# A change to a kernel

A Trainium2 kernel in raw Bass. Each change is traced through the code before it is run; then its result is given, and at the end why.

## The inputs

From the reference program:

~~~python
kernel_name = 'mk_macaron_d1_jaxref_r8_ad4abf'
_drawn_inputs = setup_inputs
def setup_inputs(seed: int=0):
    np.random.seed(seed)
    _w = jnp.asarray
    def _L0_attn_setup():
        import jax, jax.numpy as jnp
        import numpy as np
        B, N, D = (4, 512, 128)
        EPS = 1e-05
        key = jax.random.key(seed)
        kx, kq, kk, kv, ka, kg, ko = jax.random.split(key, 7)
        s = D ** (-0.5)
        return {'x': jax.random.normal(kx, (B, N, D), dtype=jnp.float32), 'gamma': jnp.ones((D,), dtype=jnp.float32), 'wq': jax.random.normal(kq, (D, D), dtype=jnp.float32) * s, 'wk': jax.random.normal(kk, (D, D), dtype=jnp.float32) * s, 'wv': jax.random.normal(kv, (D, D), dtype=jnp.float32) * s, 'wa': jax.random.normal(ka, (D, 2 * D), dtype=jnp.float32) * s, 'wg': jax.random.normal(kg, (D, D), dtype=jnp.float32) * s, 'wo': jax.random.normal(ko, (D, D), dtype=jnp.float32) * s}
    _L0_attn_in = _L0_attn_setup()
    def _L0_ffn_setup():
        import jax, jax.numpy as jnp
        import numpy as np
        B, S, D, E, H = (2, 128, 128, 16, 256)
        TOP_K = 2
        TEMP = 1.0
        key = jax.random.key(seed)
        ks = jax.random.split(key, 4)
        sc_d = 1.0 / np.sqrt(D)
        sc_h = 1.0 / np.sqrt(H)
        return {'x': jax.random.normal(ks[0], (B, S, D), dtype=jnp.float32), 'Wr': jax.random.normal(ks[1], (D, E), dtype=jnp.float32) * sc_d, 'br': jnp.zeros((E,), dtype=jnp.float32), 'W1': jax.random.normal(ks[2], (E, D, H), dtype=jnp.float32) * sc_d, 'b1': jnp.zeros((E, H), dtype=jnp.float32), 'W2': jax.random.normal(ks[3], (E, H, D), dtype=jnp.float32) * sc_h, 'b2': jnp.zeros((E, D), dtype=jnp.float32)}
    _L0_ffn_in = _L0_ffn_setup()
    _d = {'L0_attn_x': _L0_attn_in['x'], 'L0_attn_gamma': _L0_attn_in['gamma'], 'L0_attn_wq': _L0_attn_in['wq'], 'L0_attn_wk': _L0_attn_in['wk'], 'L0_attn_wv': _L0_attn_in['wv'], 'L0_attn_wa': _L0_attn_in['wa'], 'L0_attn_wg': _L0_attn_in['wg'], 'L0_attn_wo': _L0_attn_in['wo'], 'L0_ffn_Wr': _L0_ffn_in['Wr'], 'L0_ffn_br': _L0_ffn_in['br'], 'L0_ffn_W1': _L0_ffn_in['W1'], 'L0_ffn_b1': _L0_ffn_in['b1'], 'L0_ffn_W2': _L0_ffn_in['W2'], 'L0_ffn_b2': _L0_ffn_in['b2']}
    _x0 = _d['L0_attn_x']
    _d['L0_attn_x'] = jax.random.normal(jax.random.fold_in(jax.random.key(seed), 1), (32, 256, 128), dtype=_x0.dtype)
    del _x0
    return _d
def setup_inputs(seed=0):
    import zlib
    import numpy as np
    out = dict(_drawn_inputs(seed))
    spreads = {'L0_attn_gamma': (1.0, 0.2),
     'L0_ffn_br': (0.0, 0.1),
     'L0_ffn_b1': (0.0, 0.1),
     'L0_ffn_b2': (0.0, 0.1)}
    factors = {}
    for name, (base, spread) in spreads.items():
        noise = np.random.default_rng([zlib.crc32(name.encode()), seed]).standard_normal(out[name].shape)
        drawn = base * np.exp(spread * noise) if base else spread * noise
        out[name] = jnp.asarray(drawn.astype(out[name].dtype))
    for name, factor in factors.items():
        out[name] = (out[name] * factor).astype(out[name].dtype)
    return out
~~~

## The kernel

This version passes the check below. Parts that the changes do not touch are left out, as marked.

~~~python
import concourse.bass as bass
from concourse import mybir
from contextlib import ExitStack
P = 128
D = 128
B, N = 32, 256
E, H = 16, 256
G = 4
T = B * N // G // P
C = N // T
BG = B // G
NT = 2 * T + E
NP = NT // 2
SLOTS = 4
XBUF = 3
EPS = 1e-5
TINY = 1e-18
ORDER = [("N", (0, 0), None), ("R", 0, 0), ("K", 0, 0, 0), ("W", 0, 0), ("B0", 0, 0), ("N", (0, 1), None),
         ("P", 0, 0, 0), ("B", 0, 0, 0), ("R", 0, 1), ("B", 0, 0, 1), ("K", 0, 1, 0), ("W", 0, 1), ("B0", 0, 1),
         ("N", (0, 2), None), ("B", 0, 1, 0), ("N", (0, 3), None), ("R", 0, 2), ("E", 0, 0, 0, 0, 24),
         ("P", 0, 1, 0), ("G", 0, 0, 0, 4), ("K", 0, 2, 0), ("W", 0, 2), ("C", 0, 0, 0, 3), ("C", 0, 0, 3, 4),
         ("S", 0), ("B", 0, 1, 1), ("E", 0, 1, 0, 0, 24), ("N", None, 0), ("B0", 0, 2), ("R", 0, 3), ("P", 0, 2, 0),
         ("B", 0, 2, 0), ("T", 0), ("A0", 0), ("K", 0, 3, 0), ("W", 0, 3), ("B", 0, 2, 1), ("A", 0), ("I", 0),
         ("C", 0, 1, 0, 1), ("A1", 0), ("B0", 0, 3), ("G", 0, 1, 0, 2), ("C", 0, 1, 1, 2), ("E", 0, 2, 0, 0, 24),
         ("A2", 0), ("C", 0, 1, 2, 4), ("A3", 0), ("S", 1), ("C", 0, 2, 0, 1), ("N", (1, 0), 1), ("R", 1, 0),
         ("T", 1), ("A0", 1), ("P", 0, 3, 0), ("G", 0, 1, 2, 4), ("B", 0, 3, 0), ("C", 0, 2, 1, 2), ("K", 1, 0, 0),
         ("W", 1, 0), ("B", 0, 3, 1), ("G", 0, 2, 0, 4), ("A", 1), ("C", 0, 2, 2, 3), ("C", 0, 2, 3, 4), ("S", 2),
         ("I", 1), ("P", 1, 0, 0), ("A1", 1), ("E", 0, 3, 0, 0, 24), ("B0", 1, 0), ("G", 0, 3, 0, 4), ("A2", 1),
         ("B", 1, 0, 0), ("A3", 1), ("N", (1, 1), 2), ("R", 1, 1), ("B", 1, 0, 1), ("C", 0, 3, 0, 2), ("T", 2),
         ("A0", 2), ("K", 1, 1, 0), ("W", 1, 1), ("A", 2), ("C", 0, 3, 2, 3), ("P", 1, 1, 0), ("I", 2),
         ("C", 0, 3, 3, 4), ("S", 3), ("A1", 2), ("A2", 2), ("G", 1, 0, 0, 1), ("E", 1, 0, 0, 0, 24), ("A3", 2),
         ("N", (1, 2), 3), ("B0", 1, 1), ("R", 1, 2), ("T", 3), ("A0", 3), ("B", 1, 1, 0), ("G", 1, 0, 1, 4),
         ("K", 1, 2, 0), ("W", 1, 2), ("A", 3), ("C", 1, 0, 0, 2), ("I", 3), ("C", 1, 0, 2, 3), ("A1", 3), ("A2", 3),
         ("P", 1, 2, 0), ("C", 1, 0, 3, 4), ("G", 1, 1, 0, 4), ("B", 1, 1, 1), ("E", 1, 1, 0, 0, 24), ("P", 1, 3, 0),
         ("A3", 3), ("N", (1, 3), None), ("E", 1, 2, 0, 0, 4), ("B0", 1, 2), ("B", 1, 2, 0), ("R", 1, 3),
         ("E", 1, 2, 0, 4, 8), ("K", 1, 3, 0), ("E", 1, 2, 0, 8, 24), ("K", 1, 3, 1), ("W", 1, 3), ("B", 1, 2, 1),
         ("C", 1, 1, 0, 3), ("P", 1, 3, 1), ("C", 1, 1, 3, 4), ("E", 1, 3, 0, 0, 20), ("B0", 1, 3),
         ("G", 1, 2, 0, 4), ("E", 1, 3, 1, 0, 12), ("C", 1, 2, 0, 3), ("C", 1, 2, 3, 4), ("B", 1, 3, 0),
         ("B", 1, 3, 1), ("C", 1, 3, 0, 2), ("C", 1, 3, 2, 3), ("G", 1, 3, 0, 3), ("G", 1, 3, 3, 4),
         ("C", 1, 3, 3, 4)]
HALVED = ((1, 3),)
SLOT = {(f, g, 0): g for f in range(2) for g in range(G)}
SLOT.update({(f, g, 1): (g + 1) % G for f, g in HALVED})
TILES = {(f, g, h): (T * 3 // 4, T // 4)[h] if (f, g) in HALVED else T for f, g, h in SLOT}
def build(nc, x, gamma, wq, wk, wv, wa, wg, wo, wr, br, w1, b1, w2, b2, out):
    f32, bf16, i32, u32 = mybir.dt.float32, mybir.dt.bfloat16, mybir.dt.int32, mybir.dt.uint32
    ALU = mybir.AluOpType
    ACT = mybir.ActivationFunctionType
    AX = mybir.AxisListType
    ds = bass.ds
    add, sub, mult = ALU.add, ALU.subtract, ALU.mult
    x_v = x.rearrange("(g b) (c l) d -> g (b c) l d", g=G, l=T)
    out_v = out.rearrange("(g b) (c l) d -> g (b c) l d", g=G, l=T)
    rows_in = [nc.dram_tensor(f"rows_in{i}", (NT * P, D), f32, kind="Internal").ap() for i in range(G)]
    rows_out = [nc.dram_tensor(f"rows_out{i}", (NT * P, D), f32, kind="Internal").ap() for i in range(G)]
    up_weights = nc.dram_tensor("up_weights", (E, D, H + 2), f32, kind="Internal").ap()
    kind_no = {}
    turned = {}
    biases = {}
    routes, attended, projected = {}, {}, {}
    psum_before = {}
    pairs_by = {}
    pairs_at = {}
    ranks_by = {}
    gathers = []
    seen, last, pairs = {}, None, 0
    for st in ORDER:
        if st[0] == "E":
            pairs_at[st] = pairs
            pairs += st[5] - st[4]
            pairs_by[st[1:4]] = pairs
        if st[0] == "G" and st[1:3] not in gathers:
            gathers.append(st[1:3])
        ranks_by[st] = seen.get("K", 0)
        turned[st] = seen.get("B0", 0)
        biases[st] = seen.get("B", 0)
        routes[st] = seen.get("R", 0)
        attended[st], projected[st] = seen.get("A", 0), seen.get("A3", 0)
        kind_no[st] = seen.get(st[0], 0)
        seen[st[0]] = kind_no[st] + 1
        psum_before[st] = last
        if st[0] in ("R", "T", "A", "E", "A3"):
            last = st
    def rows_put(f, g, half):
        if half == 1:
            return XBUF + HALVED.index((f, g)), 16 * 2 * TILES[f, g, 1]
        rn = kind_no[("R", f, g)]
        return rn % XBUF, 16 * 2 * sum(TILES[st[1], st[2], 0] for st in kind_no if st[0] == "R"
                                       and kind_no[st] <= rn and kind_no[st] % XBUF == rn % XBUF)
    with ExitStack() as ctx:
        def sb(name, shape, dt):
            return ctx.enter_context(nc.sbuf_tensor(name, shape, dt))
        def sem(name):
            return ctx.enter_context(nc.semaphore(name))
        X = sb("X", [P, G, T, D], f32)
        XL = sb("XL", [P, XBUF, T, D], f32)
        WUP = sb("WUP", [P, SLOTS, 2, H + 2], f32)
        W2 = sb("W2", [P, E * H], f32)
        B2 = sb("B2", [P, 2, 4 * D], f32)
        CT = sb("CT", [P, 2 * P], f32)
        WA = sb("WA", [P, 6, D], f32)
        WO = sb("WO", [P, D], f32)
        WR = sb("WR", [P, E], f32)
        BR = sb("BR", [P, E], f32)
        GM = sb("GM", [P, 1], f32)
        GS = sb("GS", [P, 1], f32)
        ident = sb("ident", [P, P], f32)
        onesf = sb("onesf", [P, E], f32)
        before = sb("before", [P, P], bf16)
        ones = sb("ones", [P, P], bf16)
        iota_f = sb("iota_f", [P, NT], f32)
        keep = sb("keep", [P, E, T + 1], f32)
        IDX = sb("IDX", [P, G, T, 2], u32)
        WGT = sb("WGT", [P, G, 2, T], f32)
        TE2 = sb("TE2", [1, G, NP], i32)
        TE4 = sb("TE4", [1, G, NP // 2], i32)
        stats = sb("stats", [P, 2 * T, 6], f32)
        m2 = sb("m2", [P, 2 * T], f32)
        df = sb("df", [P, 2 * T], f32)
        var = sb("var", [P, 2 * T], f32)
        vh = sb("vh", [P, 2 * T], f32)
        rs = sb("rs", [P, 2 * T], f32)
        na = sb("na", [P, 2 * T], f32)
        nb = sb("nb", [P, 2 * T], f32)
        XT = sb("XT", [P, T * D], f32)
        LG = sb("LG", [P, T, E], f32)
        MX = sb("MX", [P, T, 8], f32)
        IX = sb("IX", [P, T, 8], u32)
        IXF = sb("IXF", [P, T, 2], f32)
        gap = sb("gap", [P, T], f32)
        gexp = sb("gexp", [P, T], f32)
        den = sb("den", [P, T], f32)
        mask = sb("mask", [P, T, E], bf16)
        cnt = sb("cnt", [P, E, T + 1], f32)
        off = sb("off", [P, E, T + 1], f32)
        nte = sb("nte", [P, E], f32)
        cum = sb("cum", [P, E], f32)
        basee = sb("basee", [P, E], f32)
        pos = sb("pos", [P, T, E], f32)
        rowf = sb("rowf", [P, T, 2], f32)
        tef = sb("tef", [1, NT], f32)
        tep = sb("tep", [1, NP], f32)
        xs = sb("xs", [P, 2, 4, D], f32)
        xsT = sb("xsT", [P, 2, 2 * P], f32)
        hidT = sb("hidT", [P, 2, 4 * P], f32)
        eo = sb("eo", [P, 2, 4, D], f32)
        got = sb("got", [P, T, 2, D], f32)
        kv = sb("kv", [P, T * P], f32)
        cr = sb("cr", [P, T, P], f32)
        ci = sb("ci", [P, T, P], f32)
        qg = sb("qg", [P, T * P], f32)
        S = sb("S", [P, 4 * T * P], f32)
        scratch = sb("scratch", [P, 512 + NT * E], f32)
        W = T * P
        tmp = [S[:, i * W:(i + 1) * W] for i in range(4)]
        XN = kv[:].rearrange("p (l d) -> p l d", l=T)
        def spans(buf, rows, count):
            return buf.rearrange("p (f j c) -> p f j c", f=rows, j=count)
        span2, span4 = spans(S[:, 0:2 * W], 4, T // 2), spans(S[:, 2 * W:3 * W], 4, T // 4)
        span8, span16 = spans(scratch[:, 0:1024], 4, T // 8), spans(XT[:, 0:4 * P], 4, 1)
        before2 = spans(S[:, 3 * W:4 * W], 2, T // 2)
        Y = XT[:, 0:4 * P].rearrange("p (f b c) -> p f b c", f=4, b=BG)
        zeros = kv[:]
        iota_i = S[:, 0:NT].bitcast(i32)
        ones_sq = S[:, 1024:1024 + P]
        comb = LG[:].rearrange("p t e -> p (t e)")
        hot = scratch[:, 0:512].rearrange("p (k t e) -> p k t e", k=2, t=T)
        sel = scratch[:, 512:1024].rearrange("p (k t e) -> p k t e", k=2, t=T)
        tcmp = scratch[0:1, 512:512 + NT * E].rearrange("p (t e) -> p t e", t=NT)
        ps = [ctx.enter_context(nc.psum_tensor(f"bank{i}", [P, 512], f32)) for i in range(8)]
        x_in = [sem(f"x_in{g}") for g in range(G)]
        zeroed = [sem(f"zeroed{i}") for i in range(G)]
        w_in, down_in, up_put = sem("w_in"), sem("down_in"), sem("up_put")
        bias_in, bias_clear = sem("bias_in"), sem("bias_clear")
        consts, zero_ready = sem("consts"), sem("zero_ready")
        comb_ready, ct_ps, ct_sb, bias_ps, biased = sem("comb_ready"), sem("ct_ps"), sem("ct_sb"), sem("bias_ps"), sem("biased")
        dve_chain, pool_chain = sem("dve_chain"), sem("pool_chain")
        rank_read, x_added, gs_ready = sem("rank_read"), sem("x_added"), sem("gs_ready")
        xl_ready, xt_ps, xt_sb, logits_ps = sem("xl_ready"), sem("xt_ps"), sem("xt_sb"), sem("logits_ps")
        gap_ready, gap_exp, mask_ready, rank_ps, rows_ready = (sem("gap_ready"), sem("gap_exp"), sem("mask_ready"),
                                                             sem("rank_ps"), sem("rows_ready"))
        experts_ready = sem("experts_ready")
        scattered = [sem(f"scattered{i}") for i in range(XBUF + len(HALVED))]
        logits_read = sem("logits_read")
        norm_ready, xn_ready_act = sem("norm_ready"), sem("xn_ready_act")
        xs_in = [sem(f"xs_in{i}") for i in range(2)]
        eo_out = [sem(f"eo_out{i}") for i in range(2)]
        up_in = [sem(f"up_in{i}") for i in range(SLOTS)]
        xsT_ps, xsT_sb, hid_ps, hid_sb = sem("xsT_ps"), sem("xsT_sb"), sem("hid_ps"), sem("hid_sb")
        eo_ps, eo_sb = sem("eo_ps"), sem("eo_sb")
        got_in = [sem(f"got_in{i}") for i in range(4)]
        combined = sem("combined")
        xn_ready, xnT_ps, xnT_sb = sem("xn_ready"), sem("xnT_ps"), sem("xnT_sb")
        proj_ps, proj_act, proj_dve = sem("proj_ps"), sem("proj_act"), sem("proj_dve")
        r2_ready, r_ready, log_ready, inv_ready = sem("r2_ready"), sem("r_ready"), sem("log_ready"), sem("inv_ready")
        m_ready = sem("m_ready")
        y_ready, wo_ps, stored = sem("y_ready"), sem("wo_ps"), sem("stored")
        block = ctx.enter_context(nc.Block())
        small_weights, down_weights, up_parts = 9 * 16, 2 * 16, 3 * 16
        @block.sync
        def _(sp):
            sp.dma_start(X[:, 0, :, :], x_v[0]).then_inc(x_in[0], 16)
            sp.dma_start(WR[:], wr).then_inc(w_in, 16)
            sp.dma_start(BR[:], br.partition_broadcast(P)).then_inc(w_in, 16)
            sp.dma_start(GM[:], gamma.rearrange("(d o) -> d o", o=1)).then_inc(w_in, 16)
            for i, w in enumerate((wq, wg, wk, wv)):
                sp.dma_start(WA[:, i, :], w).then_inc(w_in, 16)
            sp.dma_start(WA[:, 4:6, :], wa.rearrange("d (a c) -> d a c", a=2)).then_inc(w_in, 16)
            sp.dma_start(WO[:], wo).then_inc(w_in, 16)
            sp.dma_start(up_weights[:, :, 0:H], w1).then_inc(up_put, 16)
            for c in range(2):
                sp.dma_start(up_weights[:, :, H + c:H + c + 1],
                             b1[:, c * P:(c + 1) * P].rearrange("e (p o) -> e p o", o=1),
                             allow_slow_non_contiguous=True).then_inc(up_put, 16)
            sp.dma_start(X[:, 1, :, :], x_v[1]).then_inc(x_in[1], 16)
            sp.wait_ge(zero_ready, 1)
            for g in range(G):
                for i in range(NT // T):
                    sp.dma_start(rows_in[g][i * P * T:(i + 1) * P * T, :].rearrange("(p t) d -> p (t d)", p=P),
                                 zeros).then_inc(zeroed[g], 16)
                if g == 0:
                    for c in range(2):
                        sp.dma_start(W2[:].rearrange("h (e c o) -> h e c o", e=E, c=2)[:, :, c, :],
                                     w2.rearrange("e (c h) o -> c h e o", c=2)[c]).then_inc(down_in, 16)
                    sp.wait_ge(bias_clear, 1)
                    for t in range(8):
                        sp.dma_start(B2[t * E:(t + 1) * E, t // 4, t % 4 * D:(t % 4 + 1) * D], b2).then_inc(bias_in, 16)
                if g + 2 < G:
                    sp.dma_start(X[:, g + 2, :, :], x_v[g + 2]).then_inc(x_in[g + 2], 16)
            sp.wait_ge(up_put, up_parts)
            def experts(at, f, g, half, lo, hi):
                slot = SLOT[f, g, half]
                def load_rows(d, old=True):
                    if old:
                        sp.wait_ge(xsT_ps, at - 2 + d * 2)
                def load_weights(d, v, old=True):
                    words = sp.value_load(TE4[0:1, slot, ds(d + lo // 2, 1)], min_val=0, max_val=E ** 4 - 1)
                    for h in range(2):
                        u = 2 * v + h
                        if old:
                            sp.wait_ge(hid_sb, at + (h - 3) + d * 2)
                        for a in range(2):
                            e = (words // E ** (2 * h + a)) % E if 2 * h + a < 3 else words // E ** 3
                            sp.dma_start(WUP[:, u, a, :],
                                         up_weights[ds(e, 1), :, :].rearrange("o d h -> (o d) h")).then_inc(up_in[u], 16)
                def rows(d, v):
                    sp.dma_start(xs[:, v, :, :],
                                 rows_in[slot][ds((d + lo // 2) * 4 * P, 4 * P), :].rearrange("(q p) d -> p q d", p=P)).then_inc(xs_in[v], 16)
                sp.wait_ge(experts_ready, kind_no[("K", f, g, half)] + 1)
                load_weights(0, 0, at > 0)
                which, count = rows_put(f, g, half)
                sp.wait_ge(scattered[which], count)
                for d in range(2):
                    load_rows(d, at > 0)
                    rows(d, d)
                load_weights(1, 1, at > 0)
                if hi - lo > SLOTS:
                    with sp.Fori(1, (hi - lo) // SLOTS) as q:
                        for v in range(2):
                            load_rows(q * 2 + v)
                            rows(q * 2 + v, v)
                            load_weights(q * 2 + v, v)
            waiting = []
            for st in ORDER:
                if st[0] == "E":
                    experts(pairs_at[st], *st[1:])
                    for cn, g in waiting:
                        sp.wait_ge(combined, 4 * (cn + 1))
                        sp.dma_start(out_v[g], X[:, g, :, :]).then_inc(stored, 16)
                    waiting = []
                if st[0] == "C" and st[1] == 1 and st[4] == 4:
                    waiting.append((gathers.index(st[1:3]), st[2]))
            for cn, g in waiting:
                for i in range(4):
                    sp.wait_ge(combined, 4 * cn + i + 1)
                    quarter = slice(i * T // 4, (i + 1) * T // 4)
                    sp.dma_start(out_v[g][:, quarter, :], X[:, g, quarter, :]).then_inc(stored, 16)
            sp.wait_ge(stored, 16 * (G + 3 * len(waiting)))
            for u in range(2):
                sp.wait_ge(eo_out[u], 16 * (pairs // SLOTS))
        @block.gpsimd
        def _(pool):
            chain = [0]
            def link(ins):
                chain[0] += 1
                ins.then_inc(pool_chain, 1)
                pool.wait_ge(pool_chain, chain[0])
            pool.memset(zeros, 0.0).then_inc(zero_ready, 1)
            pool.memset(ones[:], 1.0)
            pool.memset(onesf[:], 1.0)
            link(pool.memset(ones_sq, 1.0))
            pool.affine_select(out=ident[:], in_=ones_sq, compare_op=ALU.is_equal, fill=0.0, base=0,
                               pattern=[[-1, P]], channel_multiplier=1)
            pool.affine_select(out=before[:], in_=ones_sq, compare_op=ALU.is_gt, fill=0.0, base=0,
                               pattern=[[1, P]], channel_multiplier=-1)
            link(pool.iota(iota_i, [[1, NT]], base=0, channel_multiplier=0))
            link(pool.memset(keep[:], 1.0))
            pool.memset(keep[:, :, 0:1], 0.0)
            pool.tensor_copy(iota_f[:], iota_i).then_inc(consts, 1)
            pool.memset(B2[:], 0.0).then_inc(bias_clear, 1)
            def scatter(n, f, g, half):
                slot, tiles = SLOT[f, g, half], TILES[f, g, half]
                b, (which, _) = kind_no[("R", f, g)] % XBUF, rows_put(f, g, half)
                pool.wait_ge(rows_ready, n + 1)
                pool.wait_ge(zeroed[slot], 16 * (NT // T))
                for j in range(T - tiles if half else 0, T if half else tiles):
                    for k in range(2):
                        pool.indirect_dma_start(rows_in[slot], bass.IndirectOffsetOnAxis(IDX[:, g, j, k:k + 1], 0),
                                                XL[:, b, j, :], None).then_inc(scattered[which], 16)
            def gather(n, f, g, lo, hi):
                half = lo * T // 4 // TILES[f, g, 0]
                rows = (2 * TILES[f, g, half] + E) * P
                for u in range(2):
                    pool.wait_ge(eo_out[u], 16 * (pairs_by[f, g, half] // SLOTS))
                for j in range(lo * T // 4, hi * T // 4):
                    if n > 0 and j % 4 == 0:
                        pool.wait_ge(combined, (n - 1) * 4 + j // 4 + 1)
                    for k in range(2):
                        pool.indirect_dma_start(got[:, j, k, :], None, rows_out[SLOT[f, g, half]][0:rows, :],
                                                bass.IndirectOffsetOnAxis(IDX[:, g, j, k:k + 1], 0)).then_inc(got_in[j // 4], 16)
            for st in ORDER:
                if st[0] == "P":
                    scatter(kind_no[("K",) + st[1:]], *st[1:])
                if st[0] == "G":
                    gather(gathers.index(st[1:3]), *st[1:])
        @block.scalar
        def _(act):
            def normalize(normed, g):
                act.wait_ge(norm_ready, normed)
                for j in range(T // 2, T):
                    ins = act.activation(XN[:, j, :], X[:, g, j, :], ACT.Identity,
                                         scale=rs[:, T + j:T + j + 1], bias=nb[:, T + j:T + j + 1])
                    if j % 4 == 3:
                        ins.then_inc(xn_ready_act, 1)
            def route(n):
                for i in range(4):
                    act.wait_ge(xt_ps, 4 * n + i + 1)
                    act.activation(XT[:, i * 512:(i + 1) * 512], ps[i][:], ACT.Copy).then_inc(xt_sb, 1)
            def weigh(n):
                act.wait_ge(gap_ready, n + 1)
                act.activation(gexp[:], gap[:], ACT.Exp).then_inc(gap_exp, 1)
            def turn_comb(n):
                if n > 0:
                    act.wait_ge(bias_ps, 4 * n)
                act.wait_ge(ct_ps, n + 1)
                act.activation(CT[:], ps[4][:, 0:2 * P], ACT.Copy).then_inc(ct_sb, 1)
            def experts(at, f, g, half, lo, hi):
                pairs = hi - lo
                def gelu(m, v, u):
                    act.wait_ge(hid_ps, at + m + 1)
                    for k in range(4):
                        ins = act.activation(hidT[:, v, k * P:(k + 1) * P], ps[2 + v][:, k * P:(k + 1) * P], ACT.Gelu,
                                             bias=WUP[:, u, k // 2, H + k % 2:H + k % 2 + 1])
                    ins.then_inc(hid_sb, 1)
                def move_eo(m, u, q=None):
                    act.wait_ge(eo_ps, at + m + 1)
                    if q is not None and u % 2 == 0:
                        act.wait_ge(eo_out[u // 2], 16 * (at // SLOTS + q))
                    act.activation(eo[:, u // 2, u % 2 * 2:u % 2 * 2 + 2, :].rearrange("p a b -> p (a b)"),
                                   ps[6 + u % 2][:, 0:256], ACT.Copy).then_inc(eo_sb, 1)
                def store(m, u):
                    act.wait_ge(eo_sb, at + m + 2)
                    act.dma_start(rows_out[SLOT[f, g, half]][ds((m + lo) * 2 * P, 4 * P), :].rearrange("(q p) d -> p q d", p=P),
                                  eo[:, u // 2, :, :]).then_inc(eo_out[u // 2], 16)
                def move_xsT(m, v):
                    act.wait_ge(xsT_ps, at + m + 1)
                    act.activation(xsT[:, v, :], ps[v][:, 0:256], ACT.Copy).then_inc(xsT_sb, 1)
                def step(m, u, q, static):
                    if not static or m < pairs:
                        gelu(m, u % 2, u)
                    if u % 2 == 1 and (not static or m >= 3):
                        store(m - 3, (u - 3) % SLOTS)
                    if not static or m + 2 < pairs:
                        move_xsT(m + 2, u % 2)
                    if not static or m >= 1:
                        late = q + (u - 1) // SLOTS
                        move_eo(m - 1, (u - 1) % SLOTS, late if not static or late + at > 0 else None)
                move_xsT(0, 0)
                move_xsT(1, 1)
                first = min(pairs, SLOTS if at else 2 * SLOTS)
                for m in range(first):
                    step(m, m % SLOTS, m // SLOTS, True)
                if first < pairs - SLOTS:
                    with act.Fori(first // SLOTS, pairs // SLOTS - 1) as q:
                        for u in range(SLOTS):
                            step(q * SLOTS + u, u, q, False)
                for m in range(max(first, pairs - SLOTS), pairs + 1):
                    step(m, m % SLOTS, m // SLOTS, True)
                store(pairs - 2, (pairs - 2) % SLOTS)
            def turn(n, routed):
                act.wait_ge(logits_ps, routed)
                for i in range(4):
                    act.wait_ge(xnT_ps, 4 * n + i + 1)
                    act.activation(XT[:, i * 512:(i + 1) * 512], ps[i][:], ACT.Copy, scale=GS[:, 0:1]).then_inc(xnT_sb, 1)
            def product(n, k):
                act.wait_ge(proj_ps, 24 * n + k + 1)
                return ps[(6 + k) % 8][:]
            def attention(n):
                for blk in range(4):
                    cols = slice(blk * 512, (blk + 1) * 512)
                    steps = slice(blk * 4, blk * 4 + 4)
                    for w, part in enumerate((cr, ci)):
                        there = product(n, 2 * blk + w)
                        act.activation(part[:, steps, :].rearrange("p a b -> p (a b)"), there, ACT.Copy)
                        act.activation(tmp[w][:, cols], there, ACT.Square).then_inc(proj_act, 1)
                for blk in range(4):
                    there = product(n, 8 + 2 * blk)
                    act.activation(kv[:, blk * 512:(blk + 1) * 512], there, ACT.Copy).then_inc(proj_act, 1)
                act.wait_ge(r2_ready, n + 1)
                act.activation(tmp[2], tmp[0], ACT.Sqrt).then_inc(r_ready, 1)
            def invert(n):
                act.wait_ge(r_ready, n + 1)
                act.activation(tmp[0], tmp[2], ACT.Ln).then_inc(log_ready, 1)
                act.wait_ge(log_ready, n + 1)
                act.activation(tmp[0], tmp[0], ACT.Exp, scale=-1.0).then_inc(inv_ready, 1)
            def gate(n):
                for blk in range(4):
                    cols = slice(blk * 512, (blk + 1) * 512)
                    act.activation(qg[:, cols], product(n, 17 + 2 * blk), ACT.Silu).then_inc(proj_act, 1)
                act.activation(tmp[1], tmp[2], ACT.Sigmoid).then_inc(m_ready, 1)
            act.wait_ge(w_in, small_weights)
            act.activation(GS[:], GM[:], ACT.Copy, scale=float(D) ** 0.5).then_inc(gs_ready, 1)
            act.wait_ge(gs_ready, 1)
            routed = normed = 0
            for st in ORDER:
                if st[0] == "N":
                    normed += 1
                if st[0] == "R":
                    route(kind_no[st])
                    routed += 1
                if st[0] == "W":
                    weigh(kind_no[st])
                if st[0] == "B0":
                    turn_comb(kind_no[st])
                if st[0] == "I":
                    invert(kind_no[st])
                if st[0] == "E":
                    experts(pairs_at[st], *st[1:])
                if st[0] == "T":
                    normalize(normed, st[1])
                    turn(kind_no[st], routed)
                if st[0] == "A":
                    attention(kind_no[st])
                if st[0] == "A1":
                    gate(kind_no[st])
        @block.tensor
        def _(pe):
            def free_banks(st):
                old = psum_before[st]
                if old is None:
                    return
                done = kind_no[old] + 1
                if st[0] == "R":
                    if ranks_by[st] > 0:
                        pe.wait_ge(rank_read, ranks_by[st])
                if st[0] != "E" and biases[st] > 0:
                    pe.wait_ge(biased, 2 * biases[st])
                if old[0] == "E":
                    pe.wait_ge(eo_sb, pairs_at[old] + old[5] - old[4])
                if old[0] == "A":
                    pe.wait_ge(proj_act, 16 * done)
                    pe.wait_ge(proj_dve, 8 * done)
                if old[0] == "A3" and st[0] != "E":
                    pe.wait_ge(x_added, 4 * done)
            def route(st, n):
                free_banks(st)
                if n == 0:
                    pe.wait_ge(consts, 1)
                if n == 0:
                    pe.wait_ge(w_in, small_weights)
                for i in range(5):
                    if i < 4:
                        pe.wait_ge(xl_ready, 4 * n + i + 1)
                        for j in range(4 * i, 4 * i + 4):
                            ins = pe.transpose(ps[i][:, j % 4 * P:(j % 4 + 1) * P], XL[:, n % XBUF, j, :], ident[:])
                        ins.then_inc(xt_ps, 1)
                    if i > 0:
                        pe.wait_ge(xt_sb, 4 * n + i)
                        for j in range(4 * i - 4, 4 * i):
                            ins = pe.matmul(ps[4][:, j * E:(j + 1) * E], XT[:, j * P:(j + 1) * P], WR[:], start=True, stop=True)
                ins.then_inc(logits_ps, 1)
            def rank(st, n):
                pe.wait_ge(mask_ready, n + 1)
                if biases[st] > 0:
                    pe.wait_ge(biased, 2 * biases[st])
                flat = mask[:].rearrange("p t e -> p (t e)")
                pe.matmul(ps[5][:, 0:T * E], before[:], flat, start=True, stop=True)
                pe.matmul(ps[5][:, T * E:2 * T * E], ones[:], flat, start=True, stop=True).then_inc(rank_ps, 1)
            def free_pair(st):
                pe.wait_ge(logits_read, routes[st])
                if ranks_by[st] > 0:
                    pe.wait_ge(rank_read, ranks_by[st])
                if biases[st] > 0:
                    pe.wait_ge(biased, 2 * biases[st])
                if attended[st] > 0:
                    pe.wait_ge(proj_act, 16 * attended[st])
                    pe.wait_ge(proj_dve, 8 * attended[st])
                if projected[st] > 0:
                    pe.wait_ge(x_added, 4 * projected[st])
            def turn_comb(st, n):
                pe.wait_ge(comb_ready, n + 1)
                free_pair(st)
                for h in range(2):
                    ins = pe.transpose(ps[4][:, h * P:(h + 1) * P], comb[:, h * P:(h + 1) * P], ident[:])
                ins.then_inc(ct_ps, 1)
            def put_bias(st, m, half):
                if m == 0:
                    pe.wait_ge(bias_in, 8 * 16)
                pe.wait_ge(ct_sb, turned[st])
                free_pair(st)
                for i in range(2):
                    pe.matmul(ps[5 - i][:], CT[:, half * P:(half + 1) * P], B2[:, i, :],
                              start=True, stop=True).then_inc(bias_ps, 1)
            def experts(st, f, g, half, lo, hi):
                at, pairs, slot = pairs_at[st], hi - lo, SLOT[f, g, half]
                free_banks(st)
                pe.wait_ge(experts_ready, kind_no[("K", f, g, half)] + 1)
                if at == 0:
                    pe.wait_ge(down_in, down_weights)
                def turn_x(m, u, q):
                    if u % 2 == 0:
                        pe.wait_ge(xs_in[u // 2], 16 * (at // SLOTS + q + 1))
                    for a in range(2):
                        ins = pe.transpose(ps[u % 2][:, a * P:(a + 1) * P], xs[:, u // 2, u % 2 * 2 + a, :], ident[:])
                    ins.then_inc(xsT_ps, 1)
                def up(m, u, q):
                    pe.wait_ge(up_in[u], 32 * (at // SLOTS + q + 1))
                    pe.wait_ge(xsT_sb, at + m + 1)
                    for a in range(2):
                        for c in range(2):
                            k = 2 * a + c
                            ins = pe.matmul(ps[2 + u % 2][:, k * P:(k + 1) * P], WUP[:, u, a, c * P:(c + 1) * P],
                                            xsT[:, u % 2, a * P:(a + 1) * P], start=True, stop=True)
                    ins.then_inc(hid_ps, 1)
                def experts_of(m):
                    both = pe.value_load(TE2[0:1, slot, ds(m + lo, 1)], min_val=0, max_val=E * E - 1)
                    return both % E, both // E
                def down(m, v, pair, old, static):
                    pe.wait_ge(hid_sb, at + m + 1)
                    if static and m == 0 and psum_before[st][0] == "A3":
                        pe.wait_ge(x_added, 4 * (kind_no[psum_before[st]] + 1))
                    if old:
                        pe.wait_ge(eo_sb, at + m - 1)
                    for a, e in enumerate(pair):
                        o = ps[6 + v][:, a * D:(a + 1) * D]
                        for c in range(2):
                            ins = pe.matmul(o, hidT[:, v, (2 * a + c) * P:(2 * a + c + 1) * P],
                                            W2[:, ds(e * H + c * D, D)], start=(c == 0), stop=(c == 1))
                    ins.then_inc(eo_ps, 1)
                def step(m, u, q, static):
                    if not static or m < pairs:
                        up(m, u, q)
                    if not static or m >= 1:
                        pair = experts_of(m - 1)
                    if not static or m + 2 < pairs:
                        turn_x(m + 2, (u + 2) % SLOTS, q + (u + 2) // SLOTS)
                    if not static or m >= 1:
                        down(m - 1, (u - 1) % 2, pair, not static or m >= 3, static)
# ... lines 559 to 568 left out
            def turn(st, n):
                free_banks(st)
                for i in range(4):
                    if i < 2:
                        pe.wait_ge(xn_ready, 2 * n + i + 1)
                    else:
                        pe.wait_ge(xn_ready_act, 2 * n + i - 1)
                    for j in range(4):
                        ins = pe.transpose(ps[i][:, j * P:(j + 1) * P], XN[:, 4 * i + j, :], ident[:])
                    ins.then_inc(xnT_ps, 1)
# ... lines 579 to 600 left out
            def project(st, n, g):
                free_banks(st)
                pe.wait_ge(y_ready, n + 1)
                for i in range(4):
                    for j in range(4):
                        ins = pe.matmul(ps[4 + i][:, j * D:(j + 1) * D], kv[:, (4 * i + j) * P:(4 * i + j + 1) * P], WO[:],
                                        start=True, stop=True)
                    ins.then_inc(wo_ps, 1)
# ... lines 609 to 630 left out
        def _(dve):
            chain = [0]
            def link(ins, times=1):
                chain[0] += times
                ins.then_inc(dve_chain, 1)
                dve.wait_ge(dve_chain, chain[0])
            def measure(g, col):
                for j in range(T):
                    ins = dve.bn_stats(stats[:, col + j, :], X[:, g, j, :])
                link(ins)
# ... lines 641 to 681 left out
            def normalize(g, out, col, tiles, ready):
                for j in range(tiles):
                    ins = dve.tensor_scalar(out[:, j, :], X[:, g, j, :], rs[:, col + j:col + j + 1], nb[:, col + j:col + j + 1],
                                            mult, add)
                    if j % 4 == 3:
                        ins.then_inc(ready, 1)
            def route(n, f, g):
# ... lines 689 to 694 left out
                dve.wait_ge(logits_ps, n + 1)
                dve.tensor_tensor(LG[:], ps[4][:, 0:T * E].rearrange("p (t e) -> p t e", t=T),
                                  BR[:].unsqueeze(1).broadcast_to([P, T, E]), add).then_inc(logits_read, 1)
                dve.wait_ge(logits_read, n + 1)
                for j in range(T):
                    ins = dve.max(MX[:, j, :], LG[:, j, :])
                link(ins)
                dve.tensor_tensor(gap[:], MX[:, :, 1], MX[:, :, 0], sub).then_inc(gap_ready, 1)
                for j in range(T):
                    ins = dve.max_index(IX[:, j, :], MX[:, j, :], LG[:, j, :])
                link(ins)
                link(dve.tensor_copy(IXF[:], IX[:, :, 0:2]))
                for k in range(2):
                    ins = dve.tensor_tensor(hot[:, k, :, :], iota_f[:, 0:E].unsqueeze(1).broadcast_to([P, T, E]),
                                            IXF[:, :, k:k + 1].broadcast_to([P, T, E]), ALU.is_equal)
                link(ins)
                dve.tensor_tensor(mask[:], hot[:, 0, :, :], hot[:, 1, :, :], add).then_inc(mask_ready, 1)
            def rank(n, f, g, half):
                slot, tiles = SLOT[f, g, half], TILES[f, g, half]
                mine = slice(T - tiles if half else 0, T if half else tiles)
                link(dve.memset(cnt[:] if tiles < T else cnt[:, :, 0:1], 0.0))
                dve.wait_ge(rank_ps, kind_no[("R", f, g)] + 1)
                counts = ps[5][:, T * E:2 * T * E].rearrange("p (t e) -> p e t", t=T)
                link(dve.tensor_copy(cnt[:, :, 1 + mine.start:1 + mine.stop], counts[:, :, mine]))
                link(dve.tensor_tensor_scan(off[:].rearrange("p e t -> p (e t)"), keep[:].rearrange("p e t -> p (e t)"),
                                            cnt[:].rearrange("p e t -> p (e t)"), 0.0, mult, add))
                link(dve.tensor_scalar(nte[:], off[:, :, T:T + 1].rearrange("p e o -> p (e o)"), 1.0 / P, 127.0 / 256.0, mult, add))
                link(dve.tensor_scalar(nte[:], nte[:], 12582912.0, -12582912.0, add, add))
                link(dve.tensor_tensor_scan(cum[:], onesf[:, 0:E], nte[:], 0.0, mult, add))
                link(dve.tensor_tensor(basee[:], cum[:], nte[:], sub))
                link(dve.scalar_tensor_tensor(out=off[:, :, 0:T], in0=basee[:].unsqueeze(2).broadcast_to([P, E, T]),
                                              scalar=float(P), in1=off[:, :, 0:T], op0=mult, op1=add))
                ins = dve.tensor_tensor(pos[:], ps[5][:, 0:T * E].rearrange("p (t e) -> p t e", t=T),
# ... lines 728 to 736 left out
                dve.tensor_copy(IDX[:, g, mine, :], rowf[:, mine, :]).then_inc(rows_ready, 1)
                link(dve.tensor_tensor(tcmp, iota_f[0:1, :].unsqueeze(2).broadcast_to([1, NT, E]),
                                       cum[0:1, :].unsqueeze(1).broadcast_to([1, NT, E]), ALU.is_ge))
                link(dve.tensor_reduce(tef[:].unsqueeze(2), tcmp, AX.X, add))
                link(dve.tensor_scalar(tef[:], tef[:], float(E - 1), None, ALU.min))
                tef2, tep2 = tef[:].rearrange("o (i a) -> o i a", a=2), tep[:].rearrange("o (i a) -> o i a", a=2)
# ... lines 743 to 747 left out
            def weigh(n, g):
                dve.wait_ge(gap_exp, n + 1)
                link(dve.tensor_scalar(den[:], gexp[:], 1.0, None, add))
                link(dve.reciprocal(den[:], den[:]))
                link(dve.tensor_scalar(WGT[:, g, 0, :], den[:], 0.5, None, mult))
                link(dve.tensor_tensor(WGT[:, g, 1, :], WGT[:, g, 0, :], gexp[:], mult))
                for k in range(2):
                    ins = dve.tensor_tensor(hot[:, k, :, :], hot[:, k, :, :],
                                            WGT[:, g, k, :].unsqueeze(2).broadcast_to([P, T, E]), mult)
                link(ins)
                dve.tensor_tensor(LG[:], hot[:, 0, :, :], hot[:, 1, :, :], add).then_inc(comb_ready, 1)
            def add_bias(m, g, half):
                for i in range(2):
                    dve.wait_ge(bias_ps, 2 * m + i + 1)
                    xq = X[:, g, half * 8 + 4 * i:half * 8 + 4 * i + 4, :].rearrange("p t d -> p (t d)")
                    dve.tensor_tensor(xq, ps[5 - i][:], xq, add).then_inc(biased, 1)
                dve.wait_ge(biased, 2 * m + 2)
            def combine(n, g, lo, hi):
                for q in range(lo, hi):
                    dve.wait_ge(got_in[q], 16 * 8 * (n + 1))
                    for k in range(2):
                        for j in range(4 * q, 4 * q + 4):
                            ins = dve.scalar_tensor_tensor(out=X[:, g, j, :], in0=got[:, j, k, :], scalar=WGT[:, g, k, j:j + 1],
                                                           in1=X[:, g, j, :], op0=mult, op1=add)
                        if k == 0:
                            link(ins)
                    ins.then_inc(combined, 1)
                dve.wait_ge(combined, 4 * n + hi)
            def attention(n, g):
                dve.wait_ge(proj_act, 16 * n + 8)
                dve.scalar_tensor_tensor(out=tmp[0], in0=tmp[0], scalar=TINY * TINY, in1=tmp[1],
                                         op0=add, op1=add).then_inc(r2_ready, 1)
                for blk in range(4):
                    cols = slice(blk * 512, (blk + 1) * 512)
                    dve.wait_ge(proj_act, 16 * n + 8 + blk + 1)
                    dve.wait_ge(proj_ps, 24 * n + 8 + 2 * (blk + 1))
                    dve.tensor_tensor(kv[:, cols], ps[(7 + 2 * blk) % 8][:], kv[:, cols], mult).then_inc(proj_dve, 1)
# ... lines 785 to 798 left out
            def scan(n):
# ... lines 800 to 810 left out
                for low, high, m in ((span2, span4, 4), (span4, span8, 2), (span8, span16, 1)):
                    for j in range(0, m, 2):
# ... lines 813 to 816 left out
                        for p, f in ((p1, 2), (p2, 3)):
                            ins = dve.tensor_tensor(p, low[:, f:f + 1, second, :].broadcast_to([P, 4, w, P]),
                                                    low[:, :, first, :], mult)
                        link(ins)
# ... lines 821 to 824 left out
                for d, rows in ((1, 4), (2, 4), (4, 4), (8, 2), (4, 2), (2, 2), (1, 2)):
# ... lines 826 to 830 left out
                    for p, f in ((p1, 2), (p2, 3)):
                        ins = dve.tensor_tensor(p, Y[:, f:f + 1, :, to].broadcast_to([P, rows, BG, m]),
                                                Y[:, 0:rows, :, at], mult)
                    link(ins)
# ... lines 835 to 841 left out
                for low, m in ((span8, 1), (span4, 2), (span2, 4)):
# ... lines 843 to 847 left out
                    for p, f in ((p1, 2), (p2, 3)):
                        ins = dve.tensor_tensor(p, low[:, f:f + 1, 0:2 * m:2, :].broadcast_to([P, 2, m, P]),
                                                before2[:, :, at, :], mult)
                    link(ins)
# ... lines 852 to 862 left out
            def add_attention(n, g):
                for i in range(4):
                    dve.wait_ge(wo_ps, 4 * n + i + 1)
                    xq = X[:, g, 4 * i:4 * i + 4, :].rearrange("p t d -> p (t d)")
                    dve.tensor_tensor(xq, ps[4 + i][:], xq, add).then_inc(x_added, 1)
                dve.wait_ge(x_added, 4 * (n + 1))
# ... lines 869 to 893 left out
_INS = ["L0_attn_x", "L0_attn_gamma", "L0_attn_wq", "L0_attn_wk", "L0_attn_wv", "L0_attn_wa", "L0_attn_wg", "L0_attn_wo",
        "L0_ffn_Wr", "L0_ffn_br", "L0_ffn_W1", "L0_ffn_b1", "L0_ffn_W2", "L0_ffn_b2"]
def kernel(**inputs):
# ... lines 897 to 901 left out
    for name in _INS:
        a = np.ascontiguousarray(inputs[name])
        arrays["in_" + name] = a
        args.append(nc.dram_tensor("in_" + name, a.shape, mybir.dt.from_np(a.dtype), kind="ExternalInput").ap())
    args.append(nc.dram_tensor("out_0", (B, N, D), mybir.dt.float32, kind="ExternalOutput").ap())
# ... lines 907 to 909 left out
~~~

## The check

Each version is built for the chip and then run in the instruction-level simulator with its race detector on. The run must end, and the outputs must be finite and agree with the reference within bounds. A version can fail by a data race, a semaphore race, a deadlock, NaN or inf, wrong values, a read of memory that it has not written, or a refusal by the build. The simulator fills memory that was never written with NaN and refuses most reads of bytes that still belong to an earlier tile. The race detector takes semaphore waits and drains, with what follows from them, as order. Queue order serves between TensorE's matmuls and transposes, except in the row-tile case below; on another engine it does not order a compute instruction's write after an earlier compute instruction's read, whatever the distance. It also counts as data races, when nothing orders them, two engines on one PSUM bank and 32-partition quadrant, reads included; two matmuls from different row tiles of one tiling mode into one bank and quadrant; and two Pool instructions in which different Q7 cores both read or both write the same 16 partitions, the cores being counted from each operand's start partition. A wait on an engine's compute instruction covers its earlier compute instructions. Most reads of SBUF or PSUM bytes last written under another tensor's name are refused, padding included.

## Change 1, to the kernel above

~~~diff
--- before.py
+++ after.py
@@ -167,6 +167,7 @@
         hot = scratch[:, 0:512].rearrange("p (k t e) -> p k t e", k=2, t=T)
         sel = scratch[:, 512:1024].rearrange("p (k t e) -> p k t e", k=2, t=T)
         tcmp = scratch[0:1, 512:512 + NT * E].rearrange("p (t e) -> p t e", t=NT)
+        pause = sb("pause", [P, 16], f32)
         ps = [ctx.enter_context(nc.psum_tensor(f"bank{i}", [P, 512], f32)) for i in range(8)]
         x_in = [sem(f"x_in{g}") for g in range(G)]
         zeroed = [sem(f"zeroed{i}") for i in range(G)]
@@ -307,6 +308,7 @@
                     for k in range(2):
                         pool.indirect_dma_start(rows_in[slot], bass.IndirectOffsetOnAxis(IDX[:, g, j, k:k + 1], 0),
                                                 XL[:, b, j, :], None).then_inc(scattered[which], 16)
+                        pool.memset(pause[:].unsqueeze(1).broadcast_to([P, 16, 16]), 0.0)
             def gather(n, f, g, lo, hi):
                 half = lo * T // 4 // TILES[f, g, 0]
                 rows = (2 * TILES[f, g, half] + E) * P
@@ -318,6 +320,7 @@
                     for k in range(2):
                         pool.indirect_dma_start(got[:, j, k, :], None, rows_out[SLOT[f, g, half]][0:rows, :],
                                                 bass.IndirectOffsetOnAxis(IDX[:, g, j, k:k + 1], 0)).then_inc(got_in[j // 4], 16)
+                        pool.memset(pause[:].unsqueeze(1).broadcast_to([P, 16, 16]), 0.0)
             for st in ORDER:
                 if st[0] == "P":
                     scatter(kind_no[("K",) + st[1:]], *st[1:])
~~~

### Trace

1. Hunks in order.
   - Hunk 1 adds the SBUF tensor `pause`, [P, 16] f32, 64 bytes per partition, allocated last among the SBUF tensors.
   - Hunk 2 adds, after each indirect DMA of `scatter`, a Pool `memset` of `pause[:].unsqueeze(1).broadcast_to([P, 16, 16])` to 0.0. It has no semaphore.
   - Hunk 3 adds the same memset after each indirect DMA of `gather`, also with no semaphore.

2. Does the space hold? T = 16, NT = 48, NP = 24. Bytes per partition:
   - X 32768, XL 24576, WUP 8256, W2 16384, B2 4096, CT 1024, WA 3072, WO 512: 90688.
   - WR 64, BR 64, GM 4, GS 4, ident 512, onesf 64, before 256, ones 256, iota_f 192, keep 1088: 2504, giving 93192.
   - IDX 512, WGT 512, TE2 384, TE4 192, stats 768, seven statistics columns 896, XT 8192: 11456, giving 104648.
   - LG 1024, MX 512, IX 512, IXF 128, gap/gexp/den 192, mask 512, cnt and off 2176, nte/cum/basee 192, pos 1024, rowf 128, tef 192, tep 96: 6688, giving 111336.
   - xs 4096, xsT 2048, hidT 4096, eo 4096, got 16384: 30720, giving 142056.
   - kv, cr, ci, qg 32768, S 32768, scratch 5120: 70656, giving 212712.

   The Trainium skill's SBUF page gives 224 KiB less 16 KiB of descriptor scratch, about 208 KiB = 212992 bytes. Adding 64 gives 212776. Rounding GM and GS up to 32 bytes each adds 56, giving 212832. Rounding every tensor to 64 adds 152 instead, giving 212928. Each total stays within about 208 KiB, with almost nothing to spare. The allocator's actual padding is not printed.

3. Is the operand legal? The partition dimension steps one row over 128 partitions. The later dims are step 0 count 16 and step 1 count 16, so every address stays inside the 64-byte row. The destination is SBUF and the start is partition 0. Each memset names every word 16 times within one instruction, always with 0.0. The skill's warning on repeated destination elements concerns one DMA. For a compute memset the Trainium skill does not say, so a builder objection to a zero-step output remains a small risk.

4. Do successive memsets race? In `scatter` for ("P", 0, 0, 0), j = 0..15 and k = 0..1 give 32 memsets with no wait between them. The middle pair, j = 7 k = 1 and j = 8 k = 0, writes the same `pause` bytes, as do the first and last. Every pair is write after write on Pool. Both operands start at partition 0 and span 128, so core c writes partitions 16c..16c+15 in both. The check's rule on different cores writing the same 16 partitions is not met here. Nothing reads `pause`.

5. Does the older line `link(pool.memset(keep[:], 1.0))` before `pool.memset(keep[:, :, 0:1], 0.0)` show that such a pair needs a wait? It guards a write after write, which leaves some doubt. The stated rule on different cores is not met by this pair. The doubt stays as a probability, not a finding.

6. Neighbours on Pool: each indirect DMA reads `IDX` and `XL[:, b, j, :]`, or `rows_out` into `got`. The memset touches none of these. `rows_ready`, `zeroed`, `eo_out` and `combined` are waited before the DMAs as before. `scattered[which]` and `got_in[j // 4]` increments still sit on the DMAs, so 32 scatters give 512 for T = 16. A quarter gather gives 4 * 2 * 16 = 128, matching `16 * 8 * (n + 1)` at n = 0.

7. The halved group: half 0 has 12 tiles, 24 DMAs and 24 memsets; half 1 has 4 tiles, 8 DMAs and 8 memsets. `rows_put` counts only DMAs, so `16 * 2 * TILES[f, g, 1]` = 128 still holds. The last gathers, ("G", 1, 3, 3, 4), have j = 12..15.

8. Can the delay hang or expose anything? A memset waits on no semaphore, so it adds no edge to a cycle. Consumers wait on semaphore counts, not time. VectorE may share the port pair with Pool, which costs time and releases when each instruction ends. `pool_chain` is used only in setup; its last wait precedes all scatters, so no count shifts.

9. Weighing: no value, semaphore count or existing access changes. The riskiest new access is the repeated unlinked overwrite of `pause`. `pause[:]` always starts at partition 0 with no reader anywhere. Tight space and the zero-step output are lesser risks. The forecast is a pass, probably slower.

Verdict before the run: it passes the check (chance of passing: 84 in 100).

### Result

The version was refused by the build.

~~~text
AssertionError: Memset output 0 (pause): the access pattern [[16, 128], [0, 16], [1, 16]] ([step, count] pairs, steps in elements) names some elements more than once. No semaphore wait can go between two writes of one instruction, and bass does not define which of them stays (an accumulating DMA loses additions). Name each element once, or split the instruction into several, each waiting for the one before to complete.
  line 910, in kernel: build(nc, *args)
  line 282, in build: @block.gpsimd
  line 326, in _: scatter(kind_no[("K",) + st[1:]], *st[1:])
  line 311, in scatter: pool.memset(pause[:].unsqueeze(1).broadcast_to([P, 16, 16]), 0.0)
~~~

## Trying a fix

Step 3 named this risk: the zero-step output. The message's [0, 16] is the broadcast dim of `pause`, whose [1, 16] repeats. Line 311, in `scatter`, stopped the build; `gather` holds the same operand. Both need the plain tile, and `link` orders each overwrite that step 5 doubted.

~~~diff
--- before.py
+++ after.py
@@ -309,5 +309,5 @@
                         pool.indirect_dma_start(rows_in[slot], bass.IndirectOffsetOnAxis(IDX[:, g, j, k:k + 1], 0),
                                                 XL[:, b, j, :], None).then_inc(scattered[which], 16)
-                        pool.memset(pause[:].unsqueeze(1).broadcast_to([P, 16, 16]), 0.0)
+                        link(pool.memset(pause[:], 0.0))
             def gather(n, f, g, lo, hi):
                 half = lo * T // 4 // TILES[f, g, 0]
@@ -321,5 +321,5 @@
                         pool.indirect_dma_start(got[:, j, k, :], None, rows_out[SLOT[f, g, half]][0:rows, :],
                                                 bass.IndirectOffsetOnAxis(IDX[:, g, j, k:k + 1], 0)).then_inc(got_in[j // 4], 16)
-                        pool.memset(pause[:].unsqueeze(1).broadcast_to([P, 16, 16]), 0.0)
+                        link(pool.memset(pause[:], 0.0))
             for st in ORDER:
                 if st[0] == "P":
~~~

Each memset now names 16 elements once, so the build should accept it. Pool waits for every memset through `pool_chain`, which orders the overwrites. The count grows by one per indirect DMA, 512 over both passes, and only Pool uses it in the printed lines. The waits depend on nothing outside Pool, so no cycle forms. The remaining risk is space, since `pause` leaves little below about 208 KiB. Chance of passing: 91 in 100.

The patched version passed the check.

The run confirms that the patched version builds and passes; it was not run on a chip. The patch cures the fault: each of the 16 words is named once. It gives up 240 of the 256 writes per partition in each pause and adds a wait after each memset. No run tested `link` apart from the plain operand, so its need is not proven. Both added memsets are mended.

## Why change 1 failed

The deciding rule comes from the message: a memset output must name each element once, because no wait can go between two writes of one instruction and Bass does not define which one stays. The rule goes by the pattern, so writing the same constant each time does not help. Before the change, the printed memsets wrote plain tiles or slices, in which no element repeats.

On a chip. The build refuses this version, so no program exists and nothing reaches a chip.

The trace in hindsight. Step 3 went wrong in its weighing. It worked out the pattern correctly and wrote that each memset "names every word 16 times within one instruction". It then set the skill's warning on repeated destination elements aside as a matter for one DMA, and called a builder objection a small risk without support. The reason the skill gives for DMAs, that no semaphore wait can go between two writes of one DMA, fits one memset equally well.

The printed broadcasts pointed the same way. `BR[:].unsqueeze(1).broadcast_to([P, T, E])` and `br.partition_broadcast(P)`, for example, are inputs; no printed output of the kernel before the change is broadcast.

Steps 4 and 5 treated the unlinked memset-to-memset overwrite as the main doubt. No run decides it, because the build stopped earlier and the patched version links both added memsets. Step 9 names that overwrite the riskiest access and ranks the repeated output below it, which is the wrong order. The byte total of step 2 recounts correctly to 212776.

To carry over. When a change adds an instruction whose output goes through `broadcast_to`, has a step of 0 with a count above 1, or has runs that overlap because they are longer than the step between them, count how often each output element is named: the builder refuses a repeat in a memset output even when every write carries the same constant. A broadcast on an input is a different case.
